# A change to a kernel

A Trainium2 kernel in Tile for eight cores. Each change is traced through the code before it is run; then its result is given, and at the end why.

## The inputs

From the reference program:

~~~python
kernel_name = 'mk_flamingo_gated_d2_seqx_r4_9e6c19'
~~~

The reference program's inputs, by name, type and shape, before any split over the cores:

~~~text
x: bfloat16 [4, 512, 256]
ctx_2048: bfloat16 [4, 512, 512]
g_xattn: bfloat16 [2]
g_ffn: bfloat16 [2]
L0_xattn_w_qkv: bfloat16 [768, 256]
L0_xattn_w_proj: bfloat16 [256, 256]
L0_xattn_b_proj: bfloat16 [256]
L0_ffn_Win: bfloat16 [256, 64]
L0_ffn_bin_: bfloat16 [64]
L0_ffn_W1: bfloat16 [64, 16]
L0_ffn_b1: bfloat16 [64, 16]
L0_ffn_W2: bfloat16 [64, 16]
L0_ffn_b2: bfloat16 [64]
L0_ffn_Wout: bfloat16 [64, 256]
L0_ffn_bout: bfloat16 [256]
L1_xattn_Wq: bfloat16 [256, 1024]
L1_xattn_Wkv: bfloat16 [512, 2048]
L1_xattn_null_kv: bfloat16 [2, 64]
L1_xattn_Wout: bfloat16 [1024, 256]
L1_xattn_ln_scale: bfloat16 [256]
L1_xattn_ln_bias: bfloat16 [256]
L1_ffn_Wg: bfloat16 [256, 8]
L1_ffn_bg: bfloat16 [8]
L1_ffn_W1: bfloat16 [8, 256, 1024]
L1_ffn_W2: bfloat16 [8, 1024, 256]
L1_ffn_W3: bfloat16 [8, 256, 1024]
~~~

## The kernel

This version passes the check below. Parts that the changes do not touch are left out, as marked.

~~~python
from contextlib import ExitStack
import concourse.bass as bass
import concourse.tile as tile
from concourse import mybir, masks
from concourse.dve_ops import TENSOR_MUL_SAT
BF = mybir.dt.bfloat16
F32 = mybir.dt.float32
FH = mybir.dt.float16
I32 = mybir.dt.int32
U32 = mybir.dt.uint32
ACT = mybir.ActivationFunctionType
ALU = mybir.AluOpType
AX = mybir.AxisListType
ET = mybir.EngineType
PAIR = ("core_a", "core_b")
# ... lines 16 to 22 stand in the diff
    return {"x": (PAIR, None, None), "ctx_2048": (PAIR, None, None)}
def forward(tc, ins, mine, outer, psO, psM, safe):
    nc = tc.nc
    DT = BF if safe else FH
    es = ExitStack()
    cst = es.enter_context(tc.sbuf_pool(name="cst", bufs=1))
    wk = es.enter_context(tc.sbuf_pool(name="wk", bufs=1))
    sm = es.enter_context(tc.sbuf_pool(name="sm", bufs=4))
    att_cm = tc.sbuf_pool(name="att", bufs=1)
    at = att_cm.__enter__()
    early_cm = tc.sbuf_pool(name="early", bufs=1, side="right")
    ea = early_cm.__enter__()
    psS_cm = tc.psum_pool(name="psS", bufs=2)
    psS = psS_cm.__enter__()
    mm = nc.tensor.matmul
    pe, ac, dv, gp = nc.tensor, nc.scalar, nc.vector, nc.gpsimd
    region = ExitStack()
    region.enter_context(tc.manual_schedule(engines={ET.PE, ET.Activation, ET.Pool}))
    zw = cst.tile([128, 512], BF, name="zw")
    dv.memset(zw[:], 0.0)
    split = [False]
    flip = [0]
    def mtag(bulk=False):
        if split[0]:
            return "m1" if bulk else "m0"
        flip[0] ^= 1
        return f"m{flip[0]}"
    def warm(k):
        if safe:
            return
        pt = psM.tile([128, 512], F32, name="pwarm", tag=mtag())
        for _ in range(k):
            mm(pt[:], zw[:, 0:128], zw[:], start=True, stop=True, skip_group_check=True)
    pid = nc.sync.partition_id()
    half = pid % 2
    xv = ins["x"][0].rearrange("(n t p) d -> n p t d", n=2, p=128)
    xin = cst.tile([128, 4, 256], BF, name="xin")
    ctx = ea.tile([128, 4, 512], BF, name="ctx")
    wqkv = ea.tile([128, 6, 256], BF, name="wqkv")
    wpr = ea.tile([128, 2, 256], BF, name="wpr")
    gg = cst.tile([128, 4], BF, name="gg")
    wsrc = ins["L0_xattn_w_qkv"].rearrange("(t p) d -> p t d", p=128)
    csrc = ins["ctx_2048"][0].rearrange("(t p) d -> p t d", p=128)
    nc.sync.dma_start(out=xin[:, 0:2, :], in_=xv[bass.ds(half, 1)].rearrange("o p t d -> p (o t) d"))
    nc.sync.dma_start(out=xin[:, 2:4, :], in_=xv[bass.ds(1 - half, 1)].rearrange("o p t d -> p (o t) d"))
    ac.dma_start(out=wqkv[:, 0:2, :], in_=wsrc[:, 0:2, :])
    ac.dma_start(out=ctx[:, :, 0:256], in_=csrc[:, :, 0:256])
    nc.sync.dma_start(out=ctx[:, :, 256:512], in_=csrc[:, :, 256:512])
    nc.sync.dma_start(out=wqkv[:, 2:6, :], in_=wsrc[:, 2:6, :])
# ... lines 72 to 74 left out
    ac.activation(junk[:], zc1[:], ACT.Exp)
    wkv = ea.tile([128, 4, 2048], BF, name="wkv")
    for c0 in (0, 1024, 512, 1536):
        nc.sync.dma_start(out=wkv[:, :, c0:c0 + 512], in_=ins["L1_xattn_Wkv"].rearrange("(c p) f -> p c f", p=128)[:, :, c0:c0 + 512])
    nc.sync.dma_start(out=gg[:, 0:2], in_=ins["g_xattn"].partition_broadcast(128))
    nc.sync.dma_start(out=gg[:, 2:4], in_=ins["g_ffn"].partition_broadcast(128))
    nc.sync.dma_start(out=wpr[:], in_=ins["L0_xattn_w_proj"].rearrange("(t p) d -> p t d", p=128))
    def load(pool, name, shape, src, p0=None):
        t = pool.tile(shape, BF, name=name)
        nc.sync.dma_start(out=t[:], in_=src)
        return t
    win = load(cst, "win", [128, 2, 64], ins["L0_ffn_Win"].rearrange("(k p) m -> p k m", p=128))
    w1b = load(cst, "w1b", [64, 1024], ins["L0_ffn_W1"].rearrange("m h -> (m h)").partition_broadcast(64))
    w1k = cst.tile([65, 1024], BF, name="w1k")
    nc.sync.dma_start(out=w1k[64:65, :], in_=ins["L0_ffn_b1"].rearrange("m h -> (m h)").unsqueeze(0))
    w2c = load(cst, "w2c", [128, 8], ins["L0_ffn_W2"].rearrange("m h -> (m h)").rearrange("(j p) -> p j", p=128))
    binc = load(cst, "binc", [64, 1], ins["L0_ffn_bin_"].unsqueeze(1))
    b2c = load(cst, "b2c", [64, 1], ins["L0_ffn_b2"].unsqueeze(1))
    wo0 = load(cst, "wo0", [64, 256], ins["L0_ffn_Wout"][:, :])
# ... lines 94 to 102 stand in the diff
    wg = load(cst, "wg", [128, 2, 8], ins["L1_ffn_Wg"].rearrange("(k p) e -> p k e", p=128))
    bgb = load(cst, "bgb", [128, 8], ins["L1_ffn_bg"].partition_broadcast(128))
    wo1 = load(cst, "wo1", [128, 8, 256], ins["L1_xattn_Wout"].rearrange("(k p) d -> p k d", p=128))
    W1, W3, W2 = [], [], []
    for e in range(8):
# ... lines 108 to 114 stand in the diff
    dv.tensor_copy(identh[:], ident[:])
    nhalf = cst.tile([128, 4], F32, name="nhalf")
    dv.memset(nhalf[:], -0.5)
    ones = cst.tile([128, 128], BF, name="ones")
# ... lines 119 to 125 stand in the diff
    io8 = cst.tile([128, 8], F32, name="io8")
    ios = cst.tile([128, 2], F32, name="ios")
    onesh = cst.tile([128, 128], FH, name="onesh")
    ltrih = cst.tile([128, 128], FH, name="ltrih")
    rk0 = cst.tile([128, 256], BF, name="rk0")
    rk1 = cst.tile([128, 128], BF, name="rk1")
    def late_consts():
        gp.iota(iof[:], [[1, 256]], base=0, channel_multiplier=0, allow_small_or_imprecise_dtypes=True)
        gp.iota(io8[:], [[1, 8]], base=0, channel_multiplier=0, allow_small_or_imprecise_dtypes=True)
        gp.iota(ios[:], [[256, 2]], base=1, channel_multiplier=2, allow_small_or_imprecise_dtypes=True)
        gp.tensor_copy(onesh[:], ones[:])
        yield
        gp.affine_select(ltrih[:], onesh[:], [[1, 128]], ALU.is_gt, 0.0, base=0, channel_multiplier=-1)
        gp.tensor_tensor(rk1[:], ltrih[:], ltrih[:], ALU.add)
        gp.tensor_tensor(rk1[:], rk1[:], ident[:], ALU.add)
        yield
        gp.tensor_copy(rk0[:, 0:128], rk1[:])
        gp.tensor_scalar(rk0[:, 128:256], ones[:], 2.0, None, ALU.mult)
        yield
    def stats(src, eps):
        st = sm.tile([128, 6], F32, name="st")
        mv = sm.tile([128, 2], F32, name="mv")
        rs = sm.tile([128, 1], F32, name="rs")
        dv.bn_stats(st[:], src)
        dv.bn_aggr(mv[:], st[:])
        ve = sm.tile([128, 1], F32, name="ve")
        dv.tensor_scalar(ve[:], mv[:, 1:2], eps, None, ALU.add)
        gp.tensor_tensor(rs[:], ve[:], nhalf[:, 0:1], ALU.pow)
        return mv, rs
    def normalize(src, out, mvrs):
        mv, rs = mvrs
        dv.tensor_scalar(out, src, mv[:, 0:1], rs[:], ALU.subtract, ALU.mult)
    def transpose_to(dst_fn, srcs):
        dt = srcs[0].dtype
        pt = psM.tile([128, 8, 128], dt, name="pt", tag=mtag())
        for i, s in enumerate(srcs):
            pe.transpose(pt[:, i, :], s, (identh if dt == FH else ident)[:])
        dst_fn(pt[:, 0:len(srcs), :])
    wqT = ea.tile([128, 2, 512], BF, name="wqT")
# ... lines 165 to 184 stand in the diff
    def trans_ctx(c, eng):
        transpose_to(lambda p: eng(ctxT[:, c:c + 2, :], p.rearrange("p (c t) k -> p c (t k)", c=2)),
                     [ctx[:, t, 128 * (c + i):128 * (c + i) + 128] for i in range(2) for t in range(4)])
# ... lines 188 to 199 stand in the diff
    warm(4)
    sts = [stats(xin[:, t, :], 1e-5) for t in range(2)]
    for t in range(2):
        normalize(xin[:, t, :], xn0[:, t, :], sts[t])
# ... lines 204 to 213 stand in the diff
    def prep_x():
        trans_wkv()
        with tc.issue_after(first.ins):
# ... lines 217 to 223 stand in the diff
        for ft in range(2):
            pk = psM.tile([128, 512], F32, name="pk", tag=mtag())
            for k in range(2):
                mm(pk[:], wqT[:, k, 128 * ft:128 * ft + 128], xnT[:, k, :], start=(k == 0), stop=(k == 1))
            dv.tensor_copy(kT[:, ft, :], pk[:])
            yield
        for tp in range(2):
            pv = psM.tile([128, 2, 256], F32, name="pv", tag=mtag())
            for t in range(2):
                for k in range(2):
                    mm(pv[:, t, :], xnT[:, k, 256 * tp + 128 * t:256 * tp + 128 * t + 128], wqT[:, k, 256:512], start=(k == 0), stop=(k == 1))
            dv.tensor_copy(vaug[:, 4 + 2 * tp:6 + 2 * tp, :, 0:16], pv[:].rearrange("p t (h d) -> p t h d", d=16))
            yield
    w2s = cst.tile([128, 8, 64], BF, name="w2s")
    bo = cst.tile([128, 256], F32, name="bo")
# ... lines 239 to 252 stand in the diff
            dv.scalar_tensor_tensor(xb0[:, t, :], bpr[:], tg[:, 0:1], xin[:, t, :], ALU.mult, ALU.add)
        w2t = ea.tile([128, 8, 64], BF, name="w2t")
        gp.affine_select(w2t[:], w2c[:].unsqueeze(2).to_broadcast([128, 8, 64]), [[128, 8], [-16, 64]], ALU.is_ge, 0.0, base=0, channel_multiplier=1)
        gp.affine_select(w2s[:], w2t[:], [[-128, 8], [16, 64]], ALU.is_ge, 0.0, base=15, channel_multiplier=-1)
        yield
        dv.tensor_scalar(bo[:], bo0[:], tg[:, 2:3], None, ALU.mult)
        gp.tensor_scalar(gsc[:], lns[:], tg[:, 1:2], None, ALU.mult)
        gp.tensor_scalar(gbi[:], lnb[:], tg[:, 1:2], None, ALU.mult)
# ... lines 261 to 267 stand in the diff
        for b in range(2):
            for t in range(4 * b, 4 * b + 4):
                pk = psM.tile([128, 512], F32, name="pk", tag=mtag(True))
                for c in range(4):
                    mm(pk[:], wkv[:, c, 128 * t:128 * t + 128], ctxT[:, c, :], start=(c == 0), stop=(c == 3))
                dv.tensor_copy(k1T[:, t, :], pk[:])
                yield
            for kt in range(4):
                pk = psM.tile([128, 512], F32, name="pk", tag=mtag(True))
                for c in range(4):
                    if b == 1 and c == 2:
                        yield
                    mm(pk[:], ctxT[:, c, 128 * kt:128 * kt + 128], wkv[:, c, 1024 + 512 * b:1024 + 512 * b + 512], start=(c == 0), stop=(c == 3))
# ... lines 281 to 290 stand in the diff
        for h in range(16):
            gp.tensor_copy(nvt[:, h, 0:64], nvb[:])
        gp.affine_select(nvx[:], nvt[:], [[1, 16], [0, 65]], ALU.is_equal, 0.0, base=0, channel_multiplier=-1)
        yield
    if safe:
        idf = cst.tile([128, 128], F32, name="idf")
        dv.tensor_copy(idf[:], ident[:])
        selc = cst.tile([128, 4, 32], F32, name="selc")
        dv.memset(selc[:], 0.0)
        for g in range(4):
            dv.tensor_copy(selc[:, g, 0:32], idf[:, 32 * g:32 * g + 32])
        selh = cst.tile([128, 16], F32, name="selh")
        dv.tensor_tensor(selh[:], selc[:, 0, 0:16], selc[:, 1, 0:16], ALU.add)
        dv.tensor_tensor(selh[:], selh[:], selc[:, 2, 0:16], ALU.add)
        dv.tensor_tensor(selh[:], selh[:], selc[:, 3, 0:16], ALU.add)
        def neg_max_rows(mx, name):
            mp = cst.tile([128, 4, 32], F32, name="mp")
            dv.memset(mp[:], 0.0)
            for g in range(4):
                dv.tensor_scalar(mp[:, g, 0:16], mx, -1.0, None, ALU.mult)
            pm = psM.tile([128, 512], F32, name="pm", tag=mtag())
            mm(pm[:, 0:128], mp[:].rearrange("p a b -> p (a b)"), idf[:], start=True, stop=True)
            mT = cst.tile([128, 128], F32, name=name)
            dv.tensor_copy(mT[:], pm[:, 0:128])
            return mT
# ... lines 316 to 345 stand in the diff
    def keys0(kt, ft):
        return ctxT[:, ft, 128 * kt:128 * kt + 128] if kt < 4 else kT[:, ft, 128 * (kt - 4):128 * (kt - 4) + 128]
    class Tile0:
# ... lines 349 to 388 stand in the diff
        def __init__(s, qt, t):
# ... lines 390 to 415 stand in the diff
            s.open = (None, 0)
            if s.t == 0:
                OnL1[qt] = wk.tile([128, 16, 64], DT, name="On1")
            for o in range(2):
                h = 2 * s.t + o
                gi = [i for i, (a, b) in enumerate(GROUPS) if a <= h < b][0]
                a, b = GROUPS[gi]
                if h == a:
                    Ot = psO.tile([128, 512], F32, name="O1", tag="o")
                    O1[gi] = Ot
# ... lines 426 to 432 stand in the diff
                    dv.tensor_copy(zs, Ov[:, :, 64])
                    zr = sm.tile([128, 7], F32, name="zr1")
                    dv.reciprocal(zr[:, 0:b - a], zs)
                    dv.tensor_tensor(OnL1[qt][:, a:b, :], Ov[:, :, 0:64], zr[:, 0:b - a].unsqueeze(2).to_broadcast([128, b - a, 64]), ALU.mult)
                    if gi < 2:
                        later(1, lambda gi=gi: out_transposes(qt, gi))
    pnT = {}
    OTs = {}
    BATCH = [(0, 3), (3, 7), (7, 8)]
    def out_transposes(qt, gi):
        if gi == 0:
            OTs[qt] = wk.tile([128, 8, 128], DT, name="OT")
        a, b = BATCH[gi]
# ... lines 446 to 456 stand in the diff
        x1b = wk.tile([128, 256], F32, name="x1b")
        gp.tensor_tensor(x1b[:], x1[:], bo[:], ALU.add)
        xn = wk.tile([128, 256], FH, name="xn")
        normalize(x1[:], xn[:], sts)
        yield
        yield
        if qt == 1:
            yield
        xT = wk.tile([128, 2, 128], FH, name="xT")
        transpose_to(lambda p: dv.tensor_copy(xT[:], p), [xn[:, 0:128], xn[:, 128:256]])
        yield
        ps = psM.tile([128, 512], F32, name="ps", tag=mtag())
        for k in range(2):
            mm(ps[0:64, 0:128], win[:, k, :], xT[:, k, :], start=(k == 0), stop=(k == 1))
        dv.tensor_scalar(sTf[0:64, :], ps[0:64, 0:128], binc[:], None, ALU.add)
        yield
        hT = wk.tile([128, 8, 128], DT, name="hT")
        for jg in range(2):
            ph = psM.tile([128, 4, 128], F32, name="ph", tag=mtag())
# ... lines 476 to 478 left out
            yield
        pg = psM.tile([128, 512], F32, name="pgf", tag=mtag())
        for j in range(8):
            mm(pg[0:64, 0:128], w2s[:, j, :], hT[:, j, :], start=(j == 0), stop=(j == 7))
        gT = wk.tile([64, 128], DT, name="gT")
        dv.tensor_scalar(gT[:], pg[0:64, 0:128], b2c[:], None, ALU.add)
        yield
        po = psM.tile([128, 512], F32, name="po", tag=mtag())
        mm(po[:, 0:256], gT[:], wo0[:], start=True, stop=True)
        x2 = wk.tile([128, 256], F32, name="x2")
        dv.scalar_tensor_tensor(x2[:], po[:, 0:256], tg[:, 2:3], x1b[:], ALU.mult, ALU.add)
        sts = stats(x2[:], 1e-5)
        x2bs[qt] = wk.tile([128, 256], F32, name="x2b", bufs=2)
        gp.tensor_tensor(x2bs[qt][:], x2[:], gbi[:], ALU.add)
        xn2 = wk.tile([128, 256], FH, name="xn2")
        normalize(x2[:], xn2[:], sts)
        yield
        yield
        if qt == 1:
            yield
# ... lines 499 to 513 stand in the diff
        yield
    T = {}
    def tail(qt):
        pp = psM.tile([128, 512], F32, name="pp1", tag=mtag())
        for k in range(7):
            mm(pp[:, 0:256], OTs[qt][:, k, :], wo1[:, k, :], start=(k == 0), stop=False)
        out_transposes(qt, 2)
        mm(pp[:, 0:256], OTs[qt][:, 7, :], wo1[:, 7, :], start=False, stop=True)
        mv, rs = stats(pp[:, 0:256], 1e-6)
        a1 = wk.tile([128, 256], F32, name="a1")
        dv.scalar_tensor_tensor(a1[:], pp[:, 0:256], mv[:, 0:1], gsc[:], ALU.subtract, ALU.mult)
        x3 = wk.tile([128, 256], F32, name="x3")
        dv.scalar_tensor_tensor(x3[:], a1[:], rs[:], x2bs[qt][:], ALU.mult, ALU.add)
        yield
        X = wk.tile([128, 256], FH, name="X", bufs=2)
        normalize(x3[:], X[:], stats(x3[:], 1e-5))
        yield
        XT = wk.tile([128, 2, 128], FH, name="XT")
        transpose_to(lambda p: dv.tensor_copy(XT[:], p), [X[:, 0:128], X[:, 128:256]])
        x3b = wk.tile([128, 256], F32, name="x3b", bufs=2)
        yield
        pl = psM.tile([128, 512], F32, name="pl", tag=mtag())
# ... lines 536 to 538 left out
        dv.tensor_tensor(lg[:], pl[:, 0:8], bgb[:], ALU.add)
# ... lines 540 to 548 left out
        M = sm.tile([128, 8], BF, name="M")
        dv.tensor_tensor(M[:], oh1[:], oh2[:], ALU.add)
# ... lines 551 to 553 left out
        ac.activation(th[:], dm[:], ACT.Tanh, scale=0.5)
        yield
        w1 = sm.tile([128, 1], F32, name="w1")
        dv.tensor_scalar(w1[:], th[:], 0.5, 0.5, ALU.mult, ALU.add)
        w2 = sm.tile([128, 1], F32, name="w2")
        dv.tensor_scalar(w2[:], th[:], -0.5, 0.5, ALU.mult, ALU.add)
        w8 = sm.tile([128, 8], F32, name="w8")
        dv.tensor_scalar(w8[:], oh1[:], w1[:], None, ALU.mult)
        dv.scalar_tensor_tensor(w8[:], oh2[:], w2[:], w8[:], ALU.mult, ALU.add)
        dv.scalar_tensor_tensor(x3b[:], X[:], tg[:, 3:4], x3[:], ALU.mult, ALU.add)
        T[qt] = (X, x3b, M, w8)
        yield
    def moe():
        mo = es.enter_context(tc.sbuf_pool(name="mo", bufs=1, reuse_waits="tile"))
        X, x3b, M, w8 = ([T[q][i] for q in range(2)] for i in range(4))
        gts = [mo.tile([128, 2, 256], BF, name=f"g{i}") for i in range(3)]
        for t in gts:
            gp.memset(t[:], 0.0)
        split[0] = True
        pc = psM.tile([128, 512], F32, name="pc", tag=mtag(True))
        for t in range(2):
            mm(pc[0:1, 0:8], ones[:, 0:1], M[t][:], start=(t == 0), stop=(t == 1))
        pr = psM.tile([128, 512], F32, name="pr", tag=mtag())
        mm(pr[:, 0:8], ltrih[:], M[0][:], start=True, stop=True, skip_group_check=True)
        mm(pr[:, 8:16], ltrih[:], M[1][:], start=True, stop=False, skip_group_check=True)
        mm(pr[:, 8:16], ones[:], M[0][:], start=False, stop=True, skip_group_check=True)
# ... lines 580 to 582 left out
        dv.tensor_scalar(cf[:], pc[0:1, 0:8], 128.5, 255.0, ALU.is_gt, ALU.mult)
        dv.tensor_scalar(cn[:, 8:16], cf[:], 1.0, None, ALU.add)
# ... lines 585 to 594 left out
        for t in range(2):
            dv.scalar_tensor_tensor(pos[:, t, :], pr[:, 8 * t:8 * t + 8], 1.0, M[t][:], ALU.add, ALU.mult)
            dv.tensor_scalar(pos[:, t, :], pos[:, t, :], -1.0, None, ALU.add)
        def gather_matrix(e):
            for t in range(2):
                dv.tensor_scalar(sw[:, t, e, :], iof[:], pos[:, t, e:e + 1], w8[t][:, e:e + 1], ALU.is_equal, ALU.mult)
        gather_matrix(0)
        set_shapes(pe, 0, [[(1, v)] for v in load_counts(ET.PE, 0)])
        set_shapes(ac, 0, [[(1, v), (256, 2)] for v in load_counts(ET.Activation, 0)])
        set_shapes(dv, 8, [[(1, v)] for v in load_counts(ET.DVE, 0)])
        po = psM.tile([128, 2, 256], F32, name="pout", tag=mtag(True))
        mm(po[:].rearrange("p a b -> p (a b)"), zrow[:, 0:128], zrow[:, 0:512], start=True, stop=False, skip_group_check=True)
        xsr = [mo.tile([128, 2, 256], BF, name=f"xs{i}") for i in range(3)]
        pys, ys, sTs, Hs = {}, {}, {}, {}
        def gather(e):
            rp, ra = pe.shape_register(e), ac.shape_register(e)
            pg = psM.tile([128, 2, 256], F32, name="pg", tag=mtag())
            for k in range(2):
                for t in range(2):
                    mm(pg[:, k, :].shape_from_register(rp), X[t][:, 128 * k:128 * k + 128], sw[:, t, e, :].shape_from_register(rp),
                       start=(k == 0 and t == 0), stop=(k == 1 and t == 1), skip_group_check=True)
            ac.activation(xsr[e % 3][:].shape_from_register(ra), pg[:].shape_from_register(ra), ACT.Copy)
        def scatter_matrix(e):
            pp = psM.tile([128, 512], F32, name="pcode", tag=mtag())
            mm(pp[:, 0:256], M[0][:, e:e + 1].to_broadcast([128, 128]), rk0[:], start=True, stop=False, skip_group_check=True)
            mm(pp[:, 128:256], M[1][:, e:e + 1].to_broadcast([128, 128]), rk1[:], start=False, stop=True, skip_group_check=True)
            sTs[e] = mo.tile([128, 2, 256], BF, name="sT", bufs=3)
            for a in range(2):
                dv.tensor_scalar(sTs[e][:, a, :], pp[:, 0:256], ios[:, a:a + 1], None, ALU.is_equal)
        def hidden(e, jg):
            rp, ra, rd1 = pe.shape_register(e), ac.shape_register(e), dv.shape_register(8 + e)
            H = [psS.tile([128, 2, 256], F32, name=f"H{a}", tag=f"h{a}") for a in range(2)]
            for a, W in enumerate((W1, W3)):
                for j in range(2):
                    c0 = 128 * (2 * jg + j)
                    for k in range(2):
                        mm(H[a][:, j, :].shape_from_register(rp), W[e][:, k, c0:c0 + 128], xsr[e % 3][:, k, :].shape_from_register(rp),
                           start=(j == 0 and k == 0), stop=(j == 1 and k == 1), skip_group_check=True)
            s1 = mo.tile([128, 2, 256], BF, name="s1", bufs=3)
            g = gts[(4 * e + jg) % 3]
            ac.activation(s1[:].shape_from_register(ra), H[0][:].shape_from_register(ra), ACT.Silu)
            for j in range(2):
                dv.custom_op(TENSOR_MUL_SAT, out=g[:, j, :].shape_from_register(rd1), in0=s1[:, j, :].shape_from_register(rd1), in1=H[1][:, j, :].shape_from_register(rd1), s0=BFMAX, s1=-BFMAX)
        def down(e, jg):
            if jg == 0:
                pys[e] = psO.tile([128, 2, 256], F32, name="py", tag="o")
            py, g = pys[e], gts[(4 * e + jg) % 3]
            r2 = pe.shape_register(8 + e)
            for j in range(2):
                w = W2[e][:, 2 * jg + j, :]
                mm(py[:, 0, :], g[:, j, 0:128], w, start=(jg == 0 and j == 0), stop=False, skip_group_check=True)
                mm(py[:, 1, :].shape_from_register(r2), g[:, j, 128:256], w.shape_from_register(r2),
                   start=False, stop=(jg == 3 and j == 1), skip_group_check=True)
            if jg == 3:
                ys[e] = mo.tile([128, 2, 256], BF, name="y", bufs=2)
                ac.copy(ys[e][:, 0, :], py[:, 0, :])
                ra2 = ac.shape_register(8 + e)
                ac.activation(ys[e][:, 1, :].shape_from_register(ra2), py[:, 1, :].shape_from_register(ra2), ACT.Copy)
        def scatter(e):
            r2 = pe.shape_register(8 + e)
            for a in range(2):
                for t in range(2):
# ... lines 657 to 659 left out
                    mm(o, sTs[e][:, a, 128 * t:128 * t + 128], r, start=False, stop=(e == 7 and a == 1 and t == 1), skip_group_check=True)
        gather_matrix(1)
        gather(0)
        for e in range(8):
            for jg in range(4):
# ... lines 665 to 667 left out
                if e == 0 and jg == 0:
                    set_shapes(pe, 8, [[(1, v)] for v in load_counts(ET.PE, 8)])
                    set_shapes(ac, 8, [[(1, v)] for v in load_counts(ET.Activation, 8)])
                if jg == 0 and e > 0:
                    down(e - 1, 3)
                elif jg > 0:
# ... lines 674 to 682 left out
        for t in range(2):
            dv.scalar_tensor_tensor(mine[:, t, :], po[:, t, :], tg[:, 3:4], x3b[t][:], ALU.mult, ALU.add)
# ... lines 685 to 691 left out
    def advance(g, k=1):
        for _ in range(k):
            next(g, None)
    gx, gw, gk, gn, gl = prep_x(), prep_w(), kv1(), nullprep(), late_consts()
    gm = [mid(0), mid(1)]
    gt = [tail(0), tail(1)]
    tiles = [Tile0(q, kp, f) for q in range(2) for kp in range(4) for f in range(4)] + [Tile1(q, t) for q in range(2) for t in range(8)]
    n = len(tiles)
    def open_late():
        early_cm.__exit__(None, None, None)
        la = es.enter_context(tc.sbuf_pool(name="late", bufs=1, side="right", reuse_waits="tile"))
        for e in range(8):
            if e >= 4:
                W3.append(load(la, f"mw3_{e}", [128, 2, 1024], ins["L1_ffn_W3"][e].rearrange("(k p) h -> p k h", p=128)))
            W2.append(load(la, f"mw2_{e}", [128, 8, 256], ins["L1_ffn_W2"][e].rearrange("(k p) d -> p k d", p=128)))
    if safe:
# ... lines 708 to 722 stand in the diff
    tiles[0].scores()
    tiles[1].scores()
    for i in range(n):
        step[0] = i
        cur[0] = starts.get(i, cur[0])
        if i == 36:
            drain(gk)
            drain(gn)
            open_late()
            split[0] = False
        tiles[i].exp()
        need = {32: gm[0], 40: gm[1]}.get(i + 2)
        if need is not None:
            tiles[i].av()
            drain(need)
            tiles[i + 2].scores()
        else:
            if i + 2 < n:
                tiles[i + 2].scores()
            if 32 <= i < 40:
                advance(cur[0])
            tiles[i].av()
        for d in [d for d in due if d[0] <= i]:
            due.remove(d)
            d[1]()
        if i == 1:
            trans_ctx(2, dv.tensor_copy)
        elif i == 3:
            advance(cur[0])
            ac.activation(tg[:], gg[:], ACT.Tanh)
        else:
            advance(cur[0])
        if i > 8:
# ... lines 756 to 772 stand in the diff
        d[1]()
    ac.activation(junk[:], zc1[:], ACT.Silu)
    drain(gt[0])
    next(gt[1])
    ptw = psS.tile([128, 512], F32, name="ptw", tag="s")
    for _ in range(8):
        mm(ptw[:], zw[:, 0:128], zw[:], start=True, stop=True, skip_group_check=True)
    drain(gt[1])
    ptw = psS.tile([128, 512], F32, name="ptw", tag="s")
    for _ in range(4):
        mm(ptw[:], zw[:, 0:128], zw[:], start=True, stop=True, skip_group_check=True)
    flag = None
    if not safe:
        zk = cst.tile([128, 64], F32, name="zk")
        gp_ok = cst.tile([128, 64], F32, name="zok")
        gp.tensor_scalar(zk[:], zall[:], Z_LO, None, ALU.is_ge)
        gp.tensor_scalar(gp_ok[:], zall[:], Z_HI, None, ALU.is_le)
        gp.tensor_tensor(zk[:], zk[:], gp_ok[:], ALU.mult)
        zm = cst.tile([128, 1], BF, name="zm")
        dv.tensor_reduce(zm[:], zk[:], AX.X, ALU.min)
        pf = psM.tile([128, 512], F32, name="pf", tag=mtag())
# ... lines 794 to 798 left out
    psS = es.enter_context(tc.psum_pool(name="psH", bufs=2))
# ... lines 800 to 804 left out
def kernel(tc, ins, outs):
    nc = tc.nc
    ins = {k: v[tuple([slice(None)] * len(v.shape))] for k, v in ins.items()}
    out = outs[0][:, :, :]
    with (tc.sbuf_pool(name="outer", bufs=1) as outer,
          tc.psum_pool(name="psO", bufs=2) as psO, tc.psum_pool(name="psM", bufs=1) as psM):
        mine = outer.tile([128, 2, 256], BF, name="mine")
        flag = forward(tc, ins, mine, outer, psO, psM, False)
        if SAFE:
            fv = nc.values_load(flag[0:1, 0:1], min_val=0, max_val=1)
            with tc.If(fv == 1):
                forward(tc, ins, mine, outer, psO, psM, True)
        with tc.sbuf_pool(name="fin", bufs=1) as fin:
            every = fin.tile([128, 8, 2, 256], BF, name="every")
            ov = out.rearrange("b (h t p) d -> p (b h) t d", h=2, p=128)
            with tc.collective(replica_groups=[list(range(8))], shared_outs=[every[:]], sems=1) as cc:
                (recv,) = cc.sems
                cc.remote_dma_broadcast_einops(every[:], mine[:], remote_sem=recv, repeat="R p t d -> S p R t d")
# ... lines 823 to 825 left out
~~~

## The check

Each version is built for the chip and then run in the instruction-level simulator with its race detector on. The run must end, and the outputs must be finite and agree with the reference within bounds. A version can fail by a data race, a semaphore race, a deadlock, NaN or inf, wrong values, a read of memory that it has not written, or a refusal by the build. The simulator fills memory that was never written with NaN and refuses most reads of bytes that still belong to an earlier tile. Tile gives a tile its slot at its first write; tiles of one tag take their slots in the order in which the code first writes them, while other ready work may be reordered; a deadlock over slots is found when the kernel is built. The race detector takes semaphore waits and drains, with what follows from them, as order. Queue order serves between TensorE's matmuls and transposes, except in the row-tile case below; on another engine it does not order a compute instruction's write after an earlier compute instruction's read, whatever the distance. It also counts as data races, when nothing orders them, two engines on one PSUM bank and 32-partition quadrant, reads included; two matmuls from different row tiles of one tiling mode into one bank and quadrant; and two Pool instructions in which different Q7 cores both read or both write the same 16 partitions, the cores being counted from each operand's start partition. A wait on an engine's compute instruction covers its earlier compute instructions. Most reads of SBUF or PSUM bytes last written under another tensor's name are refused, padding included.

## Change 1, to the kernel above

~~~diff
--- before.py
+++ after.py
@@ -16,7 +16,6 @@
 Z_LO, Z_HI = 1e-20, 1e30
 BFMAX = 3.3895313892515355e38
 GROUPS = [(0, 7), (7, 14), (14, 16)]
-SHUF = [16 + (i % 16) for i in range(32)]
 FORCE = False
 SAFE = False
 def input_shard_spec():
@@ -94,9 +93,7 @@
     bo0 = load(cst, "bo0", [128, 256], ins["L0_ffn_bout"].partition_broadcast(128))
     bpr = load(cst, "bpr", [128, 256], ins["L0_xattn_b_proj"].partition_broadcast(128))
     wq1 = load(cst, "wq1", [128, 2, 1024], ins["L1_xattn_Wq"].rearrange("(k p) f -> p k f", p=128))
-    nkc = cst.tile([128, 1], BF, name="nkc")
-    nc.sync.dma_start(out=nkc[0:64, :], in_=ins["L1_xattn_null_kv"][0].unsqueeze(1))
-    nc.sync.dma_start(out=nkc[64:128, :], in_=ins["L1_xattn_null_kv"][0].unsqueeze(1))
+    nkr = load(ea, "nkr", [128, 64], ins["L1_xattn_null_kv"][0].partition_broadcast(128))
     nvb = load(cst, "nvb", [16, 64], ins["L1_xattn_null_kv"][1].partition_broadcast(16))
     lns = load(ea, "lns", [128, 256], ins["L1_xattn_ln_scale"].partition_broadcast(128))
     lnb = load(ea, "lnb", [128, 256], ins["L1_xattn_ln_bias"].partition_broadcast(128))
@@ -108,7 +105,7 @@
         W1.append(load(cst, f"mw1_{e}", [128, 2, 1024], ins["L1_ffn_W1"][e].rearrange("(k p) h -> p k h", p=128)))
         if e < 4:
             W3.append(load(cst, f"mw3_{e}", [128, 2, 1024], ins["L1_ffn_W3"][e].rearrange("(k p) h -> p k h", p=128)))
-    vaug = at.tile([128, 8, 16, 32], BF, name="vaug")
+    vaug = at.tile([128, 8, 16, 17], BF, name="vaug")
     ident = cst.tile([128, 128], BF, name="ident")
     masks.make_identity(nc, ident[:])
     identh = cst.tile([128, 128], FH, name="identh")
@@ -119,7 +116,12 @@
     dv.memset(ones[:], 1.0)
     zrow = cst.tile([1, 512], BF, name="zrow")
     dv.memset(zrow[:], 0.0)
-    gp.memset(vaug[:, 0:4, :, 16:32], 1.0)
+    mask8 = cst.tile([128, 8], FH, name="mask8")
+    mskt = cst.tile([128, 8], FH, name="mskt")
+    gp.memset(mskt[:], 1.0)
+    gp.affine_select(mskt[:], mskt[:], [[-16, 8]], ALU.is_ge, 0.0, base=0, channel_multiplier=1)
+    gp.affine_select(mask8[:], mskt[:], [[16, 8]], ALU.is_ge, 0.0, base=15, channel_multiplier=-1)
+    gp.memset(vaug[:, :, :, 16:17], 1.0)
     tg = cst.tile([128, 4], F32, name="tg")
     zall = cst.tile([128, 64], F32, name="zall")
     iof = cst.tile([128, 256], BF, name="iof")
@@ -165,20 +167,13 @@
     xn0 = ea.tile([128, 4, 256], FH, name="xn0")
     xnT = ea.tile([128, 2, 512], FH, name="xnT")
     ctxT = at.tile([128, 4, 512], BF, name="ctxT")
-    qz = at.tile([128, 2, 2, 2, 128], DT, name="qz")
+    qz = at.tile([128, 2, 4, 4, 128], DT, name="qz")
     kT = at.tile([128, 2, 512], DT, name="kT")
-    wqm = ea.tile([128, 2, 2, 256], BF, name="wqm")
-    dv.memset(wqm[:], 0.0)
+    wqT0 = ea.tile([128, 2, 256], BF, name="wqT0")
+    q0 = [at.tile([128, 2, 128], DT, name=f"q0_{q}") for q in range(2)]
     def trans_wq():
-        pt = psM.tile([128, 8, 128], BF, name="ptq", tag=mtag())
-        for k in range(2):
-            for t in range(2):
-                pe.transpose(pt[:, 2 * k + t, :], wqkv[:, t, 128 * k:128 * k + 128], ident[:])
-        pv = pt[:, 0:4, :].rearrange("p (k t) (g o d) -> p k t g o d", k=2, o=2, d=16)
-        wv = wqm[:].rearrange("p k e (t g o d) -> p k e t g o d", t=2, o=2, d=16)
-        for k in range(2):
-            for eo in range(2):
-                ac.copy(wv[:, k, eo, :, :, eo, :], pv[:, k, :, :, eo, :])
+        transpose_to(lambda p: ac.copy(wqT0[:], p.rearrange("p (k t) c -> p k (t c)", k=2)),
+                     [wqkv[:, t, 128 * k:128 * k + 128] for k in range(2) for t in range(2)])
     def trans_wkv():
         transpose_to(lambda p: dv.tensor_copy(wqT[:], p.rearrange("p (k t) c -> p k (t c)", k=2)),
                      [wqkv[:, 2 + t, 128 * k:128 * k + 128] for k in range(2) for t in range(4)])
@@ -188,12 +183,16 @@
     def trans_x(tp):
         transpose_to(lambda p: dv.tensor_copy(xnT[:, :, 256 * tp:256 * tp + 256], p.rearrange("p (k t) q -> p k (t q)", k=2)),
                      [xn0[:, 2 * tp + t, 128 * k:128 * k + 128] for k in range(2) for t in range(2)])
-    def q_proj(qt, ft):
+    def q_proj(qt):
         pq = psM.tile([128, 2, 128], F32, name="pq", tag=mtag())
-        for eo in range(2):
+        for ft in range(2):
             for k in range(2):
-                mm(pq[:, eo, :], wqm[:, k, eo, 128 * ft:128 * ft + 128], xnT[:, k, 128 * qt:128 * qt + 128], start=(k == 0), stop=(k == 1))
-        return dv.tensor_copy(qz[:, ft, qt, :, :], pq[:])
+                mm(pq[:, ft, :], wqT0[:, k, 128 * ft:128 * ft + 128], xnT[:, k, 128 * qt:128 * qt + 128], start=(k == 0), stop=(k == 1))
+        dv.tensor_copy(q0[qt][:], pq[:])
+    def q_mask(qt, f):
+        g = f % 2
+        return dv.tensor_tensor(qz[:, qt, f, :, :], q0[qt][:, f // 2, :].unsqueeze(1).to_broadcast([128, 4, 128]),
+                                mask8[:, 4 * g:4 * g + 4].unsqueeze(2).to_broadcast([128, 4, 128]), ALU.mult)
     warm(9)
     trans_wq()
     trans_ctx(0, ac.copy)
@@ -204,10 +203,10 @@
     gp.tensor_copy(vaug[:, 0:4, :, 0:16], ctx[:, :, 256:512].rearrange("p t (h d) -> p t h d", d=16))
     trans_x(0)
     warm(1)
-    q_proj(0, 0)
-    first = q_proj(0, 1)
+    q_proj(0)
+    first = [q_mask(0, f) for f in range(4)][-1]
     warm(1)
-    wpP = cst.tile([128, 4, 256], BF, name="wpP")
+    wpT = cst.tile([128, 2, 256], BF, name="wpT")
     xb0 = cst.tile([128, 2, 256], BF, name="xb0")
     gsc = cst.tile([128, 256], F32, name="gsc")
     gbi = cst.tile([128, 256], F32, name="gbi")
@@ -217,7 +216,6 @@
             sts = [stats(xin[:, t, :], 1e-5) for t in range(2, 4)]
             for t in range(2, 4):
                 normalize(xin[:, t, :], xn0[:, t, :], sts[t - 2])
-        gp.memset(vaug[:, 4:8, :, 16:32], 1.0)
         yield
         trans_x(1)
         yield
@@ -239,14 +237,13 @@
     sTf = cst.tile([65, 128], DT, name="sTf")
     dv.memset(sTf[64:65, :], 1.0)
     def prep_w():
-        wprP = ea.tile([128, 2, 16, 32], BF, name="wprP")
-        gp.memset(wprP[:], 0.0)
-        gp.tensor_copy(wprP[:, :, :, 0:16], wpr[:].rearrange("p t (h d) -> p t h d", d=16))
-        for ft in range(2):
-            q_proj(1, ft)
-            yield
-        transpose_to(lambda p: dv.tensor_copy(wpP[:], p.rearrange("p (f t) c -> p f (t c)", f=4)),
-                     [wprP[:, t, 4 * f:4 * f + 4, :].rearrange("p j d -> p (j d)") for f in range(4) for t in range(2)])
+        q_proj(1)
+        yield
+        for f in range(4):
+            q_mask(1, f)
+        transpose_to(lambda p: dv.tensor_copy(wpT[:], p.rearrange("p (k t) c -> p k (t c)", k=2)),
+                     [wpr[:, t, 128 * k:128 * k + 128] for k in range(2) for t in range(2)])
+        yield
         gp.affine_select(w1k[0:64, :], w1b[:], [[1, 64], [0, 16]], ALU.is_equal, 0.0, base=0, channel_multiplier=-1)
         yield
         for t in range(2):
@@ -261,7 +258,8 @@
         yield
     k1T = at.tile([128, 8, 512], DT, name="k1T")
     v1 = at.tile([128, 4, 16, 65], DT, name="v1")
-    nkb = cst.tile([128, 8, 16], BF, name="nkb")
+    wqn = cst.tile([128, 2, 16], DT, name="wqn")
+    pns = {}
     nvx = cst.tile([16, 16, 65], BF, name="nvx")
     def kv1():
         gp.memset(v1[:, :, :, 64:65], 1.0)
@@ -281,10 +279,15 @@
                 dv.tensor_copy(v1[:, kt, 8 * b:8 * b + 8, 0:64], pk[:].rearrange("p (h d) -> p h d", d=64))
                 yield
     def nullprep():
-        gp.memset(nkb[:], 0.0)
-        for t in range(8):
-            gp.tensor_copy(nkb[0:64, t, 2 * t:2 * t + 1], nkc[0:64, :])
-            gp.tensor_copy(nkb[64:128, t, 2 * t + 1:2 * t + 2], nkc[64:128, :])
+        wqt = ea.tile([128, 2, 16, 64], DT, name="wqt")
+        gp.tensor_tensor(wqt[:, 0], wq1[:, 0, :].rearrange("p (h d) -> p h d", d=64), nkr[:].unsqueeze(1).to_broadcast([128, 16, 64]), ALU.mult)
+        yield
+        gp.tensor_tensor(wqt[:, 1], wq1[:, 1, :].rearrange("p (h d) -> p h d", d=64), nkr[:].unsqueeze(1).to_broadcast([128, 16, 64]), ALU.mult)
+        yield
+        for k in range(2):
+            with nc.allow_low_precision("fp16 weights"):
+                dv.tensor_reduce(wqn[:, k, :], wqt[:, k], AX.X, ALU.add)
+            yield
         nvt = ea.tile([16, 16, 65], BF, name="nvt")
         gp.memset(nvt[:], 1.0)
         yield
@@ -316,30 +319,27 @@
         def max0(qt):
             mx = cst.tile([128, 16], F32, name="mx0")
             for h in range(16):
-                ft, g, eo = h // 8, (h % 8) // 2, h % 2
+                ft = h // 8
                 S = psS.tile([128, 2, 512], F32, name="Sm", tag="s")
-                q = qz[32 * g:32 * g + 32, ft, qt, eo, :]
-                mm(S[:, 0, :], q, ctxT[32 * g:32 * g + 32, ft, :], start=True, stop=True)
-                mm(S[:, 1, :], q, kT[32 * g:32 * g + 32, ft, :], start=True, stop=True)
+                q = qz[:, qt, h // 4, h % 4, :]
+                mm(S[:, 0, :], q, ctxT[:, ft, :], start=True, stop=True)
+                mm(S[:, 1, :], q, kT[:, ft, :], start=True, stop=True)
                 dv.tensor_reduce(mx[:, h:h + 1], S[:].rearrange("p a b -> p (a b)"), AX.X, ALU.max)
             return neg_max_rows(mx[:], f"m0_{qt}")
         def max1(qt, q1):
+            nl = cst.tile([128, 16], F32, name="nl")
             pn = psM.tile([128, 512], F32, name="pnm", tag=mtag())
-            for t in range(8):
-                mm(pn[:, 0:16], q1[:, t, :], nkb[:, t, :], start=(t == 0), stop=(t == 7))
-            nl = cst.tile([128, 16], F32, name="nl")
+            mm(pn[:, 0:16], pns[qt][:], idf[0:16, 0:16], start=True, stop=True)
             dv.tensor_copy(nl[:], pn[:, 0:16])
             mx = cst.tile([128, 16], F32, name="mx1")
             for t in range(8):
                 for o in range(2):
                     S = psS.tile([128, 2, 512], F32, name="Sm", tag="s")
-                    mm(S[:, 0, :], q1[64 * o:64 * o + 64, t, :], k1T[64 * o:64 * o + 64, t, :], start=True, stop=True)
+                    mm(S[:, 0, :], q1[:, t, o, :], k1T[:, t, :], start=True, stop=True)
                     dv.tensor_reduce(mx[:, 2 * t + o:2 * t + o + 1], S[:, 0, :], AX.X, ALU.max)
             dv.tensor_tensor(mx[:], mx[:], nl[:], ALU.max)
             return neg_max_rows(mx[:], f"m1_{qt}")
         M0, M1 = {}, {}
-    ont = cst.tile([128, 16, 32], FH, name="ont")
-    dv.memset(ont[:], 0.0)
     OnL0 = {}
     OnL1 = {}
     q1s = {}
@@ -349,40 +349,35 @@
         def __init__(s, qt, kp, f):
             s.qt, s.kp, s.f = qt, kp, f
         def scores(s):
-            ft, g2 = s.f // 2, s.f % 2
-            s.S = psS.tile([128, 2, 2, 256], F32, name="S", tag="s")
+            ft = s.f // 2
+            s.S = psS.tile([128, 2, 512], F32, name="S", tag="s")
             for kk in range(2):
-                for gi in range(2):
-                    g = 2 * g2 + gi
-                    mm(s.S[:, gi, kk, :], keys0(2 * s.kp + kk, ft)[32 * g:32 * g + 32, :],
-                       qz[32 * g:32 * g + 32, ft, s.qt, :, :], start=True, stop=not safe, skip_group_check=safe)
-                    if safe:
-                        for eo in range(2):
-                            h = 8 * ft + 2 * g + eo
-                            mm(s.S[:, gi, kk, 128 * eo:128 * eo + 128], selh[32 * g:32 * g + 32, h:h + 1].to_broadcast([32, 128]),
-                               M0[s.qt][32 * g:32 * g + 32, :], start=False, stop=(eo == 1), skip_group_check=True)
+                mm(s.S[:, kk, :], keys0(2 * s.kp + kk, ft), qz[:, s.qt, s.f, :, :], start=True, stop=not safe, skip_group_check=safe)
+                if safe:
+                    for j in range(4):
+                        h = 4 * s.f + j
+                        mm(s.S[:, kk, 128 * j:128 * j + 128], selh[0:32, h:h + 1].to_broadcast([32, 128]), M0[s.qt][0:32, :],
+                           start=False, stop=(j == 3), skip_group_check=True)
         def exp(s):
-            s.P = at.tile([128, 2, 2, 2, 128], BF, name="P", tag="P", bufs=3)
-            ac.activation(s.P[:].rearrange("p a b c d -> p (a b c d)"), s.S[:].rearrange("p a b c -> p (a b c)"), ACT.Exp, scale=0.25)
+            s.P = at.tile([128, 2, 4, 128], BF, name="P", tag="P", bufs=3)
+            ac.activation(s.P[:].rearrange("p a b c -> p (a b c)"), s.S[:].rearrange("p a b -> p (a b)"), ACT.Exp, scale=0.25)
         def av(s):
             qt, kp, f = s.qt, s.kp, s.f
             if kp == 0 and f == 0:
-                O0[qt] = psO.tile([128, 4, 128], F32, name="O0", tag="o")
-                mm(O0[qt][:].rearrange("p a b -> p (a b)"), zrow[:, 0:128], zrow[:, 0:512], start=True, stop=False, skip_group_check=True)
+                O0[qt] = psO.tile([128, 16, 17], F32, name="O0", tag="o")
+                mm(O0[qt][:].rearrange("p a b -> p (a b)"), zrow[:, 0:128], zrow[:, 0:272], start=True, stop=False, skip_group_check=True)
             O = O0[qt]
             for kk in range(2):
                 for j in range(4):
-                    mm(O[32 * j:32 * j + 32, f, :], vaug[:, 2 * kp + kk, 4 * f + j, :], s.P[:, j // 2, kk, j % 2, :],
+                    mm(O[:, 4 * f + j, :], s.P[:, kk, j, :], vaug[:, 2 * kp + kk, 4 * f + j, :],
                        start=False, stop=(kp == 3 and f == 3 and kk == 1), skip_group_check=True)
             if kp == 3 and f == 3:
-                zt = wk.tile([128, 16, 32], F32, name="zt")
-                dv.transpose(zt[:].rearrange("p a b -> p (a b)"), O[:].rearrange("p a b -> p (a b)"))
+                zs = zall[:, 32 + 16 * qt:48 + 16 * qt]
+                dv.tensor_copy(zs, O[:, :, 16])
                 zc = sm.tile([128, 16], F32, name="zc")
-                dv.reciprocal(zc[:], zt[:, :, 16])
-                dv.tensor_tensor(ont[:, :, 0:16], zt[:, :, 0:16], zc[:].unsqueeze(2).to_broadcast([128, 16, 16]), ALU.mult)
-                OnL0[qt] = wk.tile([128, 4, 128], FH, name="On", bufs=2)
-                dv.transpose(OnL0[qt][:].rearrange("p a b -> p (a b)"), ont[:].rearrange("p a b -> p (a b)"))
-                gp.tensor_copy(zall[:, 32 + 16 * qt:48 + 16 * qt], zt[:, :, 16])
+                dv.reciprocal(zc[:], zs)
+                OnL0[qt] = wk.tile([128, 16, 16], FH, name="On", bufs=2)
+                dv.tensor_tensor(OnL0[qt][:], O[:, :, 0:16], zc[:].unsqueeze(2).to_broadcast([128, 16, 16]), ALU.mult)
     O0 = {}
     O1 = {}
     class Tile1:
@@ -390,26 +385,25 @@
             s.qt, s.t = qt, t
         def scores(s):
             q1 = q1s[s.qt]
-            s.S = psS.tile([128, 2, 4, 128], F32, name="S1", tag="s")
+            s.S = psS.tile([128, 4, 2, 128], F32, name="S1", tag="s")
             for kt in range(4):
-                for o in range(2):
-                    mm(s.S[:, o, kt, :], k1T[64 * o:64 * o + 64, s.t, 128 * kt:128 * kt + 128], q1[64 * o:64 * o + 64, s.t, :],
-                       start=True, stop=not safe, skip_group_check=safe)
-                    if safe:
+                mm(s.S[:, kt, :, :], k1T[:, s.t, 128 * kt:128 * kt + 128], q1[:, s.t, :, :], start=True, stop=not safe, skip_group_check=safe)
+                if safe:
+                    for o in range(2):
                         h = 2 * s.t + o
-                        mm(s.S[:, o, kt, :], selh[64 * o:64 * o + 32, h:h + 1].to_broadcast([32, 128]), M1[s.qt][64 * o:64 * o + 32, :],
-                           start=False, stop=True, skip_group_check=True)
+                        mm(s.S[:, kt, o, :], selh[0:32, h:h + 1].to_broadcast([32, 128]), M1[s.qt][0:32, :],
+                           start=False, stop=(o == 1), skip_group_check=True)
         def exp(s):
             if s.t == 0:
-                q1 = q1s[s.qt]
-                pn = psM.tile([128, 512], F32, name="pn", tag=mtag())
-                for t in range(8):
-                    mm(pn[0:16, 0:128], nkb[:, t, :], q1[:, t, :], start=(t == 0), stop=(t == 7 and not safe), skip_group_check=safe)
+                pn = pns[s.qt]
                 if safe:
-                    mm(pn[0:16, 0:128], idf[0:16, 0:16], M1[s.qt][0:16, :], start=False, stop=True, skip_group_check=True)
+                    pm = psM.tile([128, 512], F32, name="pnx", tag=mtag())
+                    mm(pm[0:16, 0:128], idf[0:16, 0:16], pn[:], start=True, stop=False, skip_group_check=True)
+                    mm(pm[0:16, 0:128], idf[0:16, 0:16], M1[s.qt][0:16, :], start=False, stop=True, skip_group_check=True)
+                    pn = pm[0:16, 0:128]
                 pnT[s.qt] = wk.tile([16, 128], BF, name="pnT")
-                ac.activation(pnT[s.qt][:], pn[0:16, 0:128], ACT.Exp, scale=0.125)
-            s.P = at.tile([128, 2, 4, 128], BF, name="P1", tag="P", bufs=3)
+                ac.activation(pnT[s.qt][:], pn if safe else pn[:], ACT.Exp, scale=0.125)
+            s.P = at.tile([128, 4, 2, 128], BF, name="P1", tag="P", bufs=3)
             ac.activation(s.P[:].rearrange("p a b c -> p (a b c)"), s.S[:].rearrange("p a b c -> p (a b c)"), ACT.Exp, scale=0.125)
         def av(s):
             qt = s.qt
@@ -426,7 +420,7 @@
                     mm(Ot[:, 0:65 * (b - a)], pnT[qt][:], nvx[:, a:b, :], start=True, stop=False, skip_group_check=True)
                 Ov = O1[gi][:, 0:65 * (b - a)].rearrange("p (h c) -> p h c", c=65)
                 for kt in range(4):
-                    mm(Ov[:, h - a, :], s.P[:, o, kt, :], v1[:, kt, h, :], start=False, stop=(h == b - 1 and kt == 3), skip_group_check=True)
+                    mm(Ov[:, h - a, :], s.P[:, kt, o, :], v1[:, kt, h, :], start=False, stop=(h == b - 1 and kt == 3), skip_group_check=True)
                 s.open = (gi, 65 * (b - a)) if h < b - 1 else (None, 0)
                 if h == b - 1:
                     zs = zall[:, 16 * qt + a:16 * qt + b]
@@ -446,11 +440,18 @@
         Onf = OnL1[qt][:].rearrange("p h d -> p (h d)")
         transpose_to(lambda p: dv.tensor_copy(OTs[qt][:, a:b, :], p), [Onf[:, 128 * k:128 * k + 128] for k in range(a, b)])
     x2bs = {}
+    q1z = [at.tile([128, 8, 2, 128], DT, name=f"q1z{q}") for q in range(2)]
+    for q in range(2):
+        for o in range(2):
+            gp.memset(q1z[q][64 - 64 * o:128 - 64 * o, :, o, :], 0.0)
     def mid(qt):
-        On = OnL0[qt]
+        O0T = wk.tile([128, 2, 128], FH, name="O0T")
+        Of = OnL0[qt][:].rearrange("p h d -> p (h d)")
+        transpose_to(lambda p: dv.tensor_copy(O0T[:], p), [Of[:, 0:128], Of[:, 128:256]])
+        yield
         pp = psM.tile([128, 512], F32, name="pp", tag=mtag())
-        for f in range(4):
-            mm(pp[:, 0:256], On[:, f, :], wpP[:, f, :], start=(f == 0), stop=(f == 3))
+        for f in range(2):
+            mm(pp[:, 0:256], O0T[:, f, :], wpT[:, f, :], start=(f == 0), stop=(f == 1))
         x1 = wk.tile([128, 256], F32, name="x1")
         dv.scalar_tensor_tensor(x1[:], pp[:, 0:256], tg[:, 0:1], xb0[:, qt, :], ALU.mult, ALU.add)
         sts = stats(x1[:], 1e-5)
@@ -499,15 +500,22 @@
         xT2 = wk.tile([128, 2, 128], FH, name="xT2")
         transpose_to(lambda p: dv.tensor_copy(xT2[:], p), [xn2[:, 0:128], xn2[:, 128:256]])
         yield
-        q1 = wk.tile([128, 8, 128], DT, name="q1", bufs=2)
+        q1 = q1z[qt]
         for t4 in range(2):
             pq = psM.tile([128, 4, 128], F32, name="pq1", tag=mtag())
             for t in range(4):
                 for k in range(2):
                     mm(pq[:, t, :], wq1[:, k, 128 * (4 * t4 + t):128 * (4 * t4 + t) + 128], xT2[:, k, :], start=(k == 0), stop=(k == 1))
-            dv.tensor_copy(q1[:, 4 * t4:4 * t4 + 4, :], pq[:])
+            for o in range(2):
+                r = slice(64 * o, 64 * o + 64)
+                (ac.copy if o else dv.tensor_copy)(q1[r, 4 * t4:4 * t4 + 4, o, :], pq[r])
             if t4 == 0:
                 yield
+        pn = psM.tile([128, 512], F32, name="pn", tag=mtag())
+        for k in range(2):
+            mm(pn[0:16, 0:128], wqn[:, k, :], xT2[:, k, :], start=(k == 0), stop=(k == 1))
+        pns[qt] = wk.tile([16, 128], F32, name="pns", bufs=2)
+        dv.tensor_copy(pns[qt][:], pn[0:16, 0:128])
         q1s[qt] = q1
         if safe:
             M1[qt] = max1(qt, q1)
@@ -708,15 +716,6 @@
         drain(gx)
         M0[0] = max0(0)
         M0[1] = max0(1)
-    def zacc(i):
-        if safe:
-            return
-        if i < 32:
-            mm(O0[tiles[i].qt][:].rearrange("p a b -> p (a b)"), zw[:, 0:128], zw[:], start=False, stop=False, skip_group_check=True)
-        else:
-            gi, k = tiles[i].open
-            if gi is not None:
-                mm(O1[gi][:, 0:k], zw[:, 0:128], zw[:, 0:k], start=False, stop=False, skip_group_check=True)
     split[0] = True
     starts = {0: gx, 8: gw, 17: gm[0], 32: gm[1], 41: gt[0]}
     cur = [gx]
@@ -756,17 +755,11 @@
             advance(gl)
         if i > 12:
             advance(gn)
-        if i < 2:
-            zacc(i)
-        elif 4 <= i < 32:
-            if i % 8 in (0, 3, 6) or i in (5, 31):
+        if 4 <= i < 32:
+            if i % 2 or i < 8:
                 advance(gk)
-            else:
-                zacc(i)
         elif i < 36:
             advance(gk, 2)
-        else:
-            zacc(i)
         if i == 16:
             drain(gw)
     for d in due:
~~~

### Trace

1. Hunks, in order:
 - `SHUF` goes.
 - `nkc` gives way to `nkr` [128,64] in `ea`.
 - `vaug` shrinks to 17 columns per head.
 - `mskt`/`mask8` are built on Pool, and one memset covers all ones columns of `vaug`.
 - `qz` becomes [128,2,4,4,128]. `wqm` becomes `wqT0`, and `q0` is new in `at`.
 - `q_proj` now takes `qt` only; `q_mask` is new; `first` is the last mask product.
 - `wpP` becomes `wpT`, and the `prep_w` steps change.
 - `nkb` becomes `wqn` plus `pns`, and `nullprep` is rewritten.
 - The safe helpers change.
 - `Tile0` and `Tile1` use K=128 matmuls, and `O0` is [128,16,17].
 - `q1z` is zeroed on Pool, `mid` gains transposes, and a `pn` matmul is added.
 - `zacc` goes and the `gk` pacing changes.

2. Safe paths. `SAFE = False` leaves only `forward(..., False)`, so DT is FH and the edits under `if safe` are never built.

3. Mask. The first `affine_select` keeps p-16b >= 0 and the second 15-p+16b >= 0, so `mask8[p,b]` is 1 exactly when p//16 = b. For f=0, j=0: block 0 of `q0[:,0]`, head 0. For f=2, j=1: `f // 2` = 1, g=0, block 1, head 9. For f=3, j=3: block 7 of half 1, head 15. A K=128 product with the other rows of q zero equals the per-head score. `ctxT` and `kT` are written on all 128 partitions, so the zeros meet finite numbers.

4. Is `qz[:,1]` written before `tiles[16].scores()`? That call comes at i=14. `starts` sets `gw` at 8: i=8 runs `q_proj(1)`, i=9 the four `q_mask(1, f)`. It reads columns 128 to 255 of `xnT`, from `trans_x(0)`. Closed by program order.

5. `wqT0` and `wpT`. The four transposes come in (k,t) order and `"p (k t) c -> p k (t c)"` matches both. `wpT[:,f,:]` then holds features 128f and up, which is what `O0T[:, f, :]` carries.

6. PSUM of layer 0. `S` [128,2,512] F32 is two banks; each `s.S[:, kk, :]` takes 512 columns, one bank. psS at 2 bufs takes 4 banks, psO 2, psM 2: 8. `O0` takes 16*17*4 = 1088 bytes in one bank. The zrow matmul with `start=True` covers columns 0 to 271 on 128 partitions, so every later `start=False` adds. First trip: `O[:, 0, :]` from P [128,128] and `vaug` [128,17]; last: head 15, columns 255 to 271. The Trainium skill's PSUM page says the bits clear over the bank and set per written column, which fits this order.

7. Normaliser. `vaug[:, :, :, 16:17]` is set to 1 for all eight key tiles; values fill 0:16, tiles 0-3 by Pool and 4-7 by DVE in `prep_x`. Tile 8's `av` at i=8 follows the `gx` steps at i=5 and 6. `zs` goes into `zall[:, 32:64]` by DVE, so all 64 columns are written. Each DVE instruction here has at most one PSUM input. Closed by `dv.tensor_copy(zs, O[:, :, 16])`.

8. `wqn`. `gn` advances from i=13: two products, then two reductions, complete at i=16. `mid(0)` first advances at 17. The fp16 reduction sits inside `allow_low_precision`. `wqt` and `nkr` live in `ea`, which closes at i=36 after `drain(gn)`. The sum over d of q[h,d]·nk[d] equals xT2 against wq1·nk, so `pn` holds the same null logits. `pns` has 2 bufs and is read by the ACT Exp at t=0.

9. `q1z`. For o=0 Pool zeroes partitions 64-127 of plane 0 and DVE writes 0-63; for o=1 Pool zeroes 0-63 of plane 1 and ACT writes 64-127. Every byte is written under this name. In PSUM, DVE reads quadrants 0-1 of `pq` and ACT quadrants 2-3: different quadrants, no conflict. `pn` takes the next psM slot after both readers; each reader stands earlier in program order, so no cycle arises.

10. Pool cores. `gp.memset(q1z[q][64 - 64 * o:128 - 64 * o, :, o, :], 0.0)` with o=0 starts at partition 64, so cores counted from there are 0-3 on 64-127. Its printed Pool neighbour before, `gp.tensor_copy(vaug[:, 0:4, :, 0:16], ...)`, writes 64-127 with cores 4-7. No data dependence joins the two, and the Trainium skill says consecutive Pool instructions are no barrier between cores. Do they share bytes? `vaug` and `q1z` are distinct live tiles of `at`, so no byte is common. The Pool rule as worded names partitions rather than bytes, so an ordering wait is not shown for it. This stays open as the main risk. The two memsets of one `q` touch disjoint partitions.

11. `mskt` in-place select. Memset, select and second select all start at partition 0, so the same core handles the same rows, and Tile tracks the dependence.

12. `kv1` pacing. Steps fall at i=4-7, then odd i from 9 to 31: 16 steps, then two per i to 35. `k1T[:, 0]` is needed at i=30 and `k1T[:, 7]` at i=37. Even with one extra yield after the first memset, step 13 falls at i=25, covering all `k1T`. `v1` heads 8-15 are needed at i=36, after `drain(gk)`.

13. `mid` timing. `OnL0[0]` is made at i=15 and `mid(0)` starts at 17; `OnL0[1]` at i=31 and `mid(1)` at 32. The extra yield is harmless because `drain(need)` finishes them at i=30 and 38. Removing `zacc` only removes matmuls that added zeros; no semaphore wait is printed with it.

14. Space. `at` grows: vaug -3840, qz +6144, q0 +1024, q1z +8192, so +11520. `wk` changes by -4096 (q1) -2048 (zt) +512 +1024 = -4608; `cst` by about -2200. Net near +4.7 KB while `late` is open. From the printed tiles: cst about 79.0 KB, wk 22.0, at 50.6, late 49.2, outer 1.0, sm a few, roughly 206,000 bytes against about 212,800. Some 7 KB remain; left-out lines hold a few small tiles more. It should fit.

15. Weighing. Arithmetic, write-before-read, banks and slots all close. What remains is possible rather than certain: the partition-64 Pool memset under the core rule (B), then space (H). The riskiest new access is `q1z`; its values close with the complementary slices `r` and `64 - 64 * o`. The forecast is a pass, with a data race as the main alternative.

Verdict before the run: it passes the check (chance of passing: 66 in 100).

### Result

The version read memory that it had not written, or went out of bounds.

~~~text
concourse.bass_interp.WorkerFailure: Worker process crashed during simulation: 1 (exit code 1), 2 (exit code 1), 3 (exit code 1), 4 (exit code 1), 5 (exit code 1), 6 (exit code 1), 7 (exit code 1), 8 (exit code 1)
Worker 1 raised RuntimeError: Attempt to read data for sbuf tensor ctxT_241 (id: 65) accessed memory that's uninitialized
(The other workers' errors are in this exception's `raised`, and on stderr.)
~~~

## Trying a fix

The message says a read of `ctxT` met bytes not yet written. `trans_ctx(0, ac.copy)` fills planes 0 and 1 before the loop; planes 2 and 3 come from `trans_ctx(2, dv.tensor_copy)` at i=1. The change dropped the branch `if i < 2:` with `zacc(i)`, so i=0 now fails `4 <= i < 32` and falls into `elif i < 36:`, which runs `advance(gk, 2)`. Even if the first step of `kv1` is only a memset, the second multiplies by `ctxT[:, c, :]` for c up to 3, one trip before planes 2 and 3 are written. Step 12 counted from i=4 and missed this. A repair has to keep `kv1` out of trips 0 and 1. A lower bound of 2 does so and keeps the two old double advances at i=2 and 3; moving `trans_ctx` would alter an untouched order.

~~~diff
--- before.py
+++ after.py
@@ -759,5 +759,5 @@
             if i % 2 or i < 8:
                 advance(gk)
-        elif i < 36:
+        elif 2 <= i < 36:
             advance(gk, 2)
         if i == 16:
~~~

At i=2 all four planes of `ctxT` have been written in program order, so each `kv1` matmul gets its dependence. The pace gives 4 steps at i=2 and 3, 16 up to i=31 and 8 more, 28 for about 21, so `k1T` and `v1` are in time. No tile is added, and the space total stays. The first fault may hide another: the Pool memsets of `q1z` from partition 64, though their bytes are disjoint from their neighbours'. A pass is likely. Chance of passing: 83 in 100.

The patched version passed the check.

The run confirms that holding `gk` back removes the fault; the patched version was not run on a chip. The patch cures the fault and keeps the whole change and the earlier kernel's start of `gk`. "A repair has to keep `kv1` out of trips 0 and 1" is too strong: in trip 1 `trans_ctx(2, dv.tensor_copy)` stands before the branch, so a bound of 1 would also keep the order. The patch's bound of 2 also gives up the two advances of trip 1, which the earlier kernel did not have either.

## Why change 1 failed

The rule, from the message and the stated check, is that a matmul may not read bytes not yet written; PE stands in `manual_schedule`, and a read issued before its writer has no write to wait for. The deleted arm protected the order. The code prints no yield after the first memset of `kv1()`, so the failing trip issued two products. By the code a chip would be harmed too (not run): `k1T[:, 0]` and `k1T[:, 1]` would be built from stale bytes.

The trace in hindsight. Step 12 went wrong: "Steps fall at i=4-7, then odd i from 9 to 31". It asked whether `gk` finishes in time, never whether it starts too early. Running i=0 through the printed branch as far as the first matmul of `kv1`, and then finding the call under `if i == 1`, would have shown it. In the failing version i=0 to 3 adds eight steps to the step's count; in the patched version i=2 and 3 still add four.

Step 13, "Removing `zacc` only removes matmuls that added zeros", is false: the arm also kept i=0 and 1 out of the next branch.

Step 14 missed `OnL0`, which falls from 2048 to 1024 bytes, so `wk` changes by -5632, not -4608, and the net is near +3.7 KB, not +4.7 KB.

Step 15, "Arithmetic, write-before-read, banks and slots all close", is false for write-before-read.

The risk in step 10, the partition-64 Pool memset of `q1z`, is unchanged in the patched version and raised nothing there.

To carry over. When an arm is removed from an `if`/`elif` chain that paces generators, evaluate the remaining chain at the first indices, and check that each buffer read by the step now issued there has already been written in program order.
